# A change to a kernel

A Trainium2 kernel in raw Bass. Each change is traced through the code before it is run; then its result is given, and at the end why.

## The inputs

From the reference program:

~~~python
kernel_name = 'mk_adj_seq_d1_adj_128_027991'
_drawn_inputs = setup_inputs
def setup_inputs(seed: int = 0):
    np.random.seed(seed)
    _w = jnp.asarray
    def _rec_inputs():
        import jax
        import jax.numpy as jnp
        _gk = jax.random.key(seed)
        x = -0.003407 + 1.001 * jax.random.normal(jax.random.fold_in(_gk, 1), (3327, 128), jnp.float32)
        _a = jax.random.bernoulli(jax.random.fold_in(_gk, 2), 0.00120228, (3327, 3327))
        adj = _a.astype(jnp.int32)
        return x, adj
    x, adj = _rec_inputs()
    def _L0_gnn_setup():
        import jax, jax.numpy as jnp
        import numpy as np
        LAYER_IDX = 2
        T = 5
        K = 2
        EXP_DILATION = False
        QUANTILES = (0.25, 0.5, 0.75)
        SELF_RATIO = 0.5
        USE_SELF = True
        RESIDUAL = True
        key = jax.random.key(seed)
        kx, ka, kw = jax.random.split(key, 3)
        N, D = (1024, 128)
        x = jax.random.normal(kx, (N, D), dtype=jnp.float32)
        A = (jax.random.uniform(ka, (N, N)) < 0.05).astype(jnp.int32)
        W = jax.random.normal(kw, (D, D), dtype=jnp.float32) / np.sqrt(D).astype(np.float32)
        b = jnp.zeros((D,), dtype=jnp.float32)
        return {'x': x, 'A': A, 'W': W, 'b': b}
    _L0_gnn_all = _L0_gnn_setup()
    _L0_gnn_in = {k: v for k, v in _L0_gnn_all.items() if k in ('W', 'b', )}
    del _L0_gnn_all
    return {
        "x": x,
        "adj": adj,
        "L0_gnn_W": _L0_gnn_in["W"],
        "L0_gnn_b": _L0_gnn_in["b"],
    }
def setup_inputs(seed=0):
    import zlib
    import numpy as np
    out = dict(_drawn_inputs(seed))
    spreads = {'L0_gnn_b': (0.0, 0.1)}
    factors = {}
    for name, (base, spread) in spreads.items():
        noise = np.random.default_rng([zlib.crc32(name.encode()), seed]).standard_normal(out[name].shape)
        drawn = base * np.exp(spread * noise) if base else spread * noise
        out[name] = jnp.asarray(drawn.astype(out[name].dtype))
    for name, factor in factors.items():
        out[name] = (out[name] * factor).astype(out[name].dtype)
    return out
~~~

## The kernel

This version passes the check below. Parts that the changes do not touch are left out, as marked.

~~~python
from contextlib import ExitStack
import concourse.bass as bass
import numpy as np
from concourse import mybir
F32 = mybir.dt.float32
BF16 = mybir.dt.bfloat16
I32 = mybir.dt.int32
U32 = mybir.dt.uint32
ALU = mybir.AluOpType
ACT = mybir.ActivationFunctionType
AX = mybir.AxisListType
P = 128
D = 128
NT = 26
NP = NT * P
BLOCKS = ((0, 3), (3, 6), (6, 9), (9, 12), (12, 15), (15, 18), (18, 22), (22, 26))
COUNT_FIRST = (7, 12, 14, 18, 19)
NB = len(BLOCKS)
PAIRS = 3
ALONE = 2 * PAIRS
LAST = NB - 1
# ... lines 22 to 27 left out
SW = NP // STRIPS
HW = SW // 2
QW = SW // 4
QSTEP = 256
ID_BITS = 10
KEYS = 8
MID = 16
# ... lines 35 to 37 left out
NDUMMY = NB * P + MID
ROWS = DUMMY + NDUMMY
# ... lines 40 to 46 stand in the diff
def block_of(t):
    return next(b for b, (first, end) in enumerate(BLOCKS) if first <= t < end)
# ... lines 49 to 52 left out
def build(nc, N, x_table, xT_in, adj, wT_in, b, flag_rows, out):
    with ExitStack() as ctx:
        def sb(name, shape, dt):
            return ctx.enter_context(nc.sbuf_tensor(name, shape, dt))
        def psum(name, shape, dt=F32):
            return ctx.enter_context(nc.psum_tensor(name, shape, dt))
        def sem(name):
            return ctx.enter_context(nc.semaphore(name))
# ... lines 61 to 64 left out
        w_pool = sb("w_pool", [P, D], F32)
# ... lines 66 to 70 left out
        ident = sb("ident", [P, P], F32)
        ones_bf = sb("ones_bf", [P, P], BF16)
        ones_f = sb("ones_f", [P, P], F32)
        before, whole = [sb("before", [P, P], BF16)[:]], [sb("whole", [P, P], BF16)[:]]
# ... lines 75 to 83 left out
        dummy_row = sb("dummy_row", [P, NB + 1], F32)
# ... lines 85 to 115 left out
        bound_s = [sb(f"bound_s{i}", [P, 2], F32) for i in range(2)]
# ... lines 117 to 125 left out
        gath_s = [sb(f"gath_s{i}", [P, KEYS, D], F32) for i in range(2)]
# ... lines 127 to 130 left out
        pick = sb("pick", [P, 3, D], F32)
        a_low, a_sum = order[:, 0:4, :], pick[:, 0:2, :]
        agg = sb("agg", [P, NB, D], F32)
        spots = [sb(f"spots{i}", [P, 3 * P], F32) for i in range(2)]
        comb = [sb(f"comb{i}", [P, WIDE * P], F32) for i in range(2)]
        y_sb = sb("y_sb", [P, D], F32)
        res = [sb(f"res{i}", [P, WIDE, D], F32) for i in range(2)]
        mrec = sb("mrec", [MID, 35], F32)
        mwords = sb("mwords", [MID, 32], I32)
# ... lines 140 to 144 left out
        mtop = sb("mtop", [MID, MID], F32)
        mgone = sb("mgone", [MID, 3], F32)
# ... lines 147 to 165 stand in the diff
        bad = sb("bad", [P, NB + 2 * NT], F32)
        bad_t = sb("bad_t", [P, 2, NB], F32)
        places = sb("places", [P, NT, 2], F32)
        negative = sb("negative", [P, 2 * NT], F32)
        slow_sum = sb("slow_sum", [P, 1], F32)
        slow_n = sb("slow_n", [P, 1], I32)
# ... lines 172 to 184 left out
        late_spots = free[:, 0:4 * WIDE * P].rearrange("p (b r) -> p b r", b=4)
        mval = free[:, 4 * WIDE * P:5 * WIDE * P].rearrange("p (g m s) -> p g m s", g=2, m=MID)
# ... lines 187 to 189 left out
        msort = quads_a[:, 0, 0:2, :].rearrange("p g (m s) -> p g m s", s=8)
# ... lines 191 to 198 left out
        def late_at(b):
            return late_pairs[:, b - 2, :] if b < 4 else late_spots[:, b - 4, 0:rows_of(b)]
        ps_w = [[psum(f"ps_w{i}{h}", [P, 512]) for h in range(2)] for i in range(2)]
        ps_place = psum("ps_place", [P, 512])
        ps_out = [psum(f"ps_out{i}", [P, 512]) for i in range(2)]
        ps_comb = psum("ps_comb", [P, 512])
        ps_class = [bank[:, 0:NT].rearrange("p (t c) -> p t c", c=2) for bank in (ps_place, ps_out[1])]
        ps_mid = ps_w[0][0][:, 0:NB]
        ps_mT = ps_w[0][0][:, 256:512]
# ... lines 208 to 216 stand in the diff
        s_step = sem("vector_step")
        s_bzero = sem("bias_rows_cleared")
# ... lines 219 to 224 left out
        s_kept = sem("places_kept")
        s_class = sem("rows_classed")
        s_place = sem("places_counted")
        s_hot = sem("hot_ready")
        s_w = sem("words_filled")
        s_wread = sem("words_read")
        s_ismid = sem("mid_flags_ready")
        s_midsum = sem("mid_flags_summed")
# ... lines 233 to 238 stand in the diff
        s_rows = sem("rows_of_slots_ready")
        s_spots = sem("spots_ready")
        s_near = sem("distances_ready")
        s_spots_late = sem("late_spots_ready")
        s_pads = sem("pads_written")
        s_gath_a = sem("rows_a_gathered")
        s_gath_b = [sem(f"rows_b_gathered{i}") for i in range(2)]
        s_gath_s = [sem(f"rows_alone_gathered{i}") for i in range(2)]
# ... lines 247 to 259 stand in the diff
        s_scat = sem("mid_rows_added")
        s_mkeys = sem("mid_keys_ready")
        s_mspread = sem("mid_keys_spread")
        s_mdiag = sem("mid_weights_ready")
        s_mwide = sem("mid_weights_spread")
# ... lines 265 to 268 left out
        s_slps = sem("slow_count_in_psum")
# ... lines 270 to 273 left out
        s_mval = sem("mid_values_ready")
        s_magg = sem("mid_agg_ready")
        s_myps = sem("mid_y_in_psum")
        s_my = sem("mid_y_ready")
        s_slsum = sem("slow_summed")
        s_sln = sem("slow_count_ready")
# ... lines 280 to 290 left out
        def _(sp):
            def load(t):
                if t >= RING:
                    sp.wait_ge(s_sq, t - RING + 1)
                if t >= IN_FLIGHT:
                    u = t - IN_FLIGHT
                    sp.wait_ge(s_adj[u % RING], 16 * (u // RING + 1))
                sp.dma_start(adj_ring[t % RING][:], adj[t * P:(t + 1) * P, :]).then_inc(s_adj[t % RING], 16)
            def write_out(u):
                first, end = BLOCKS[u]
                sp.wait_ge(s_res, u + 1)
                sp.dma_start(out[first * P:end * P, :].rearrange("(t p) d -> p t d", p=P),
                             res[u % 2][:, 0:end - first, :]).then_inc(s_out[u], 16)
            for t in range(NT):
                load(t)
            sp.dma_start(xT[:, 0:EARLY * P], xT_in[:, 0:EARLY * P]).then_inc(s_xT, 16)
            sp.dma_start(xT[:, EARLY * P:NP], xT_in[:, EARLY * P:NP]).then_inc(s_xT_late, 16)
# ... lines 308 to 315 stand in the diff
                    sp.wait_ge(s_res, LAST + 1)
                else:
# ... lines 318 to 323 stand in the diff
                sp.wait_ge(s_out[LAST], 32)
                sp.wait_ge(s_scat, 16)
                sp.dma_start(flag_rows[0:NP].rearrange("(t p) -> p t", p=P), over_i[:],
                             allow_slow_non_contiguous=True).then_inc(s_slsc, 16)
                sp.wait_ge(s_slbad, 16 * (NB + 1))
                sp.dma_start(slow_row, flag_rows[0:N].rearrange("(a n) -> a n", a=1)).then_inc(s_slin, 16)
                sp.wait_ge(s_slin, 16)
                with sp.Fori(0, N) as r:
                    is_slow = sp.value_load(slow_row[0:1, bass.ds(r, 1)], min_val=0, max_val=1)
                    with sp.If(is_slow > 0):
                        sp.dma_start(a_row[:, 0:N], adj[bass.ds(r, 1), 0:N].broadcast_to([P, N])).then_inc(s_ra, 16)
                        sp.wait_ge(s_ro, 1)
                        sp.sem_clear(s_ro)
                        sp.dma_start(out[bass.ds(r, 1), :].rearrange("a d -> d a"), out_col[:],
                                     allow_slow_non_contiguous=True).then_inc(s_rw, 16)
                        sp.wait_ge(s_rw, 16)
                        sp.sem_clear(s_rw)
            for u in range(LAST):
                sp.wait_ge(s_out[u], 16)
            sp.wait_ge(s_out[LAST], 32)
            sp.wait_ge(s_scat, 16)
        @block.gpsimd
        def _(pool):
            steps = [0]
            def step(ins):
                steps[0] += 1
                ins.then_inc(s_pool_step, 1)
                pool.wait_ge(s_pool_step, steps[0])
# ... lines 352 to 380 left out
            numbers(meta[:, :, 1], [[P, NT]], 0, 0)
            step(numbers(meta[:, :, 2], [[0, NT]], 0, 1))
            nc.gpsimd.sem_inc(s_const, 1)
            step(nc.gpsimd.memset(ident[:], 0.0))
# ... lines 385 to 390 stand in the diff
            numbers(row_nos[:], [[1, WIDE * P]], 1, 0)
            numbers(row_base[:, 0:ALONE + 1], [[3 * P, ALONE + 1]], -1, 0)
            nc.gpsimd.memset(row_base[:, LAST:NB], float(BLOCKS[LAST][0] * P - 1))
            numbers(dummy_row[:], [[P, NB + 1]], DUMMY, 1)
# ... lines 395 to 404 left out
            nc.gpsimd.sem_inc(s_const, 1)
# ... lines 406 to 425 left out
            gather_alone(1)
            pool.wait_ge(s_midx, 1)
# ... lines 428 to 435 stand in the diff
            pool.wait_ge(s_my, 1)
# ... lines 437 to 442 stand in the diff
                flags = flag_rows.rearrange("(r a) -> r a", a=1)
                for c in range(NB + 1):
# ... lines 445 to 450 left out
        def _(act):
# ... lines 452 to 466 left out
            def write_pads(j):
                act.wait_ge(s_first, j - 1)
                nc.scalar.activation(gath_b[j % 2][:, KEYS - 2:KEYS, :], pads[:], ACT.Copy).then_inc(s_pads, 1)
            def comb_copy(b):
                n = rows_of(b)
                act.wait_ge(s_combps, b + 1)
                if b >= 2:
                    act.wait_ge(s_outps, b - 1)
                nc.scalar.activation(comb[b % 2][:, 0:n], ps_comb[:, 0:n], ACT.Copy).then_inc(s_comb, 1)
            def out_copy(b):
# ... lines 477 to 480 left out
                nc.scalar.activation(res[b % 2][:, 0:n, :], ps_out[b % 2][:, 0:n * D].rearrange("p (t d) -> p t d", d=D),
                                     ACT.Copy).then_inc(s_res, 1)
            def find_spots(b):
                at = late_at(b)
                act.wait_ge(s_rows, b // 2 + 1 if b < ALONE else b - PAIRS + 1)
                nc.scalar.activation(at, row_nos[:, 0:rows_of(b)], ACT.Square, bias=row_use[:, b:b + 1],
                                     scale=-1.0).then_inc(s_near, 1)
                act.wait_ge(s_near, b - 1)
                nc.scalar.activation(at, at, ACT.Relu, bias=ones_f[:, 0:1], scale=-1.0).then_inc(s_spots_late, 1)
# ... lines 490 to 494 left out
            for t in range(NT):
# ... lines 496 to 499 left out
                if t == 8:
                    act.wait_ge(s_vconst, 1)
                    for u in range(2):
                        last = nc.scalar.activation(mgath[:, u, :], mid_pads[:], ACT.Copy)
                    last.then_inc(s_mpads, 1)
# ... lines 505 to 509 left out
            find_spots(2)
            find_spots(3)
# ... lines 512 to 520 stand in the diff
            find_spots(7)
            out_copy(3)
# ... lines 523 to 527 left out
            nc.scalar.activation(mspots[:], row_nos[0:MID, :], ACT.Square, bias=mlast[:, 2:3],
                                 scale=-1.0).then_inc(s_mnear, 1)
            act.wait_ge(s_mnear, 1)
            nc.scalar.activation(mspots[:], mspots[:], ACT.Relu, bias=ones_f[0:MID, 0:1],
                                 scale=-1.0).then_inc(s_mspots, 1)
# ... lines 533 to 535 left out
            for sign in range(2):
                for u in range(2):
                    last = nc.scalar.activation(
                        mval[:, sign, :, u * 8:u * 8 + 8],
                        ps_mT[:, u * P:(u + 1) * P].rearrange("p (m s) -> p m s", s=8), ACT.Copy,
                        scale=-1.0 if sign else 1.0)
            last.then_inc(s_mval, 1)
# ... lines 543 to 551 stand in the diff
                                 ACT.Copy).then_inc(s_res, 1)
        @block.tensor
        def _(pe):
            def count_places(t):
                pe.wait_ge(s_class, t + 1)
                b = block_of(t)
                first = BLOCKS[b][0]
                at = place_of(t)
                nc.tensor.matmul(at, level_row, level[:, t, :], start=True, stop=False, skip_group_check=True)
                for u in range(first, t + 1):
                    up = before if u == t else whole
                    if b < ALONE:
                        six = b % 2
                        nc.tensor.matmul(at, up[0], classes[:, u, :], start=False, stop=False, skip_group_check=True)
                        last = nc.tensor.matmul(at[:, six:six + 1], up[1], classes[:, u, 1 - six:2 - six],
                                                start=False, stop=(u == t), skip_group_check=True)
                    else:
                        last = nc.tensor.matmul(at[:, 0:1], up[0], classes[:, u, 0:1], start=False, stop=(u == t),
                                                skip_group_check=True)
                last.then_inc(s_place, 1)
            def number_words(b):
                if b >= 2:
                    pe.wait_ge(s_wread, b - 1)
                for h in range(2):
                    part = slice(h * HW, (h + 1) * HW)
                    nc.tensor.matmul(ps_w[b % 2][h][:, 0:HW], unit_rows[:], word_no[:, part],
                                     start=True, stop=False, skip_group_check=True)
            def fill_words(t):
                b = block_of(t)
                end = t == last_tile(b)
                pe.wait_ge(s_hot, t + 1)
                for s in range(STRIPS):
                    for h in range(2):
                        first = s * SW + h * HW
                        last = nc.tensor.matmul(ps_w[b % 2][h][:, 0:HW], hot[t % 3][:, s, :],
# ... lines 587 to 591 left out
                last.then_inc(s_w, 1)
            def count_mid():
                pe.wait_ge(s_midsum, 1)
                nc.tensor.matmul(ps_mid, before[0], is_mid[:], start=True, stop=False, skip_group_check=True)
                nc.tensor.matmul(ps_mid[:, 1:NB], whole[0], mid_sum[:, 0:NB - 1], start=False, stop=True,
                                 skip_group_check=True).then_inc(s_mplace, 1)
            def collect_mid():
                pe.wait_ge(s_mhot, 1)
                for b in range(NB):
# ... lines 601 to 611 stand in the diff
                else:
                    pe.wait_ge(s_spots_late, b - 1)
                    at = late_at(b)
                if b >= 1:
                    pe.wait_ge(s_comb, b)
                nc.tensor.matmul(ps_comb[:, 0:rows_of(b)], agg[:, b, :], at, start=True, stop=True).then_inc(s_combps, 1)
            def own_part(b):
                first, end = BLOCKS[b]
# ... lines 620 to 626 left out
                if b == 1:
                    pe.wait_ge(s_kept, 1)
                if b >= 2:
                    pe.wait_ge(s_res, b - 1)
                bank = ps_out[b % 2]
# ... lines 632 to 637 left out
            def listed_part(b):
                first, end = BLOCKS[b]
                pe.wait_ge(s_comb, b + 1)
                for t in range(end - first):
                    last = nc.tensor.matmul(ps_out[b % 2][:, t * D:(t + 1) * D], comb[b % 2][:, t * P:(t + 1) * P],
                                            w_pool[:], start=False, stop=True, skip_group_check=True)
                last.then_inc(s_outps, 1)
            last_first, last_end = BLOCKS[LAST]
            def last_bank(t):
                return ps_out[1 - t // 2][:, t % 2 * D:t % 2 * D + D]
            def own_part_last():
                pe.wait_ge(s_res, LAST)
                for h in range(2):
                    nc.tensor.matmul(ps_out[1 - h][:, 0:2 * D], ones_bf[0:3 * SPACE, :],
                                     b_parts[:, 0:2, :].rearrange("p t d -> p (t d)"), start=True, stop=False,
                                     skip_group_check=True)
                for t in range(WIDE):
                    nc.tensor.matmul(last_bank(t), xT[:, (last_first + t) * P:(last_first + t + 1) * P], w_dense[:],
                                     start=False, stop=False, skip_group_check=True)
# ... lines 657 to 671 stand in the diff
                    pe.wait_ge(s_my, 1)
                for t in range(2 * h, 2 * h + 2):
# ... lines 674 to 683 stand in the diff
            pe.wait_ge(s_const, 1)
            count_places(0)
            for t in range(NT):
                if t + 1 < NT and t in COUNT_FIRST:
# ... lines 688 to 712 left out
            turn(5)
            pe.wait_ge(s_mkeys, 1)
# ... lines 715 to 742 stand in the diff
                pe.wait_ge(s_slin, 16)
                with pe.Fori(0, N) as r:
                    is_slow = pe.value_load(slow_row[0:1, bass.ds(r, 1)], min_val=0, max_val=1)
                    with pe.If(is_slow > 0):
                        pe.wait_ge(s_rc, 1)
                        pe.sem_clear(s_rc)
                        nc.tensor.matmul(ps_comb[:, 0:1], wT[:], comb_col[:], start=True, stop=True).then_inc(s_rp, 1)
        @block.vector
        def _(dve):
            v = nc.vector
            steps = [0]
            def did(ins):
                steps[0] += 1
                ins.then_inc(s_step, 1)
                return steps[0]
            def need(n):
                dve.wait_ge(s_step, n)
            def step(ins):
                need(did(ins))
# ... lines 762 to 770 left out
            def prepare():
# ... lines 772 to 791 left out
                dve.sem_inc(s_vconst, 1)
            def place_rows(t):
                dve.wait_ge(s_place, t + 1)
# ... lines 795 to 805 left out
                last.then_inc(s_hot, 1)
            def list_words(b):
# ... lines 808 to 813 left out
                dve.sem_inc(s_wread, 1)
            def find_keys(blocks):
# ... lines 816 to 820 left out
                v.tensor_scalar(is_mid[:, first:end], n, 11.0, 2.0, ALU.is_ge, ALU.mult).then_inc(s_ismid, 1)
# ... lines 822 to 862 left out
            def list_pair(j):
# ... lines 864 to 869 left out
                dve.sem_inc(s_idx_a, 1)
# ... lines 871 to 874 left out
                dve.sem_inc(s_idx_b, 1)
# ... lines 876 to 881 left out
                dve.sem_inc(s_rows, 1)
            def list_alone(i):
# ... lines 884 to 895 left out
                dve.sem_inc(s_rows, 1)
# ... lines 897 to 899 left out
            def place_mid():
                dve.wait_ge(s_mplace, 1)
                v.tensor_tensor(hot_mid[:], slot_code[:, 0:MID].unsqueeze(1).broadcast_to([P, NB, MID]),
                                ps_mid.unsqueeze(2).broadcast_to([P, NB, MID]), ALU.is_equal).then_inc(s_mhot, 1)
                did(v.tensor_scalar(bad_t[:, 1, :], ps_mid, float(MID - OUT_OF_CLASS), None, ALU.is_lt))
            def low_high(dst_lo, dst_hi, a, c):
                if dst_lo is not None:
                    last = v.tensor_tensor(dst_lo, a, c, ALU.min)
                if dst_hi is not None:
                    last = v.tensor_tensor(dst_hi, a, c, ALU.max)
                did(last)
            def layer_done():
                need(steps[0])
            def pool_a(j):
# ... lines 914 to 921 left out
                dve.sem_inc(s_agg_a, 1)
# ... lines 923 to 931 left out
            def merge_quads():
                A, B, S = quads_a, quads_b, merged
# ... lines 934 to 940 left out
            def merge_middle():
                S = merged
                low_high(S[:, 4:6, :], S[:, 6:8, :], S[:, 10:12, :], S[:, 0:2, :])
                layer_done()
            def pool_b_ends():
                S, T = merged, order
                v.tensor_tensor(T[:, 3, :], S[:, 3, :], S[:, 4, :], ALU.max)
                step(v.tensor_tensor(T[:, 0:3, :], S[:, 3:8:2, :], S[:, 4:9:2, :], ALU.min))
            def pool_b_picks(j):
                T = order
# ... lines 951 to 953 left out
                v.tensor_tensor(agg[hi, 2 * j, :], pick[hi, 0, :], pick[hi, 1, :], ALU.add)
                step(v.tensor_tensor(agg[lo, 2 * j + 1, :], pick[lo, 0, :], pick[lo, 1, :], ALU.add))
                dve.sem_inc(s_agg_b, 1)
            def gathered_b(j):
# ... lines 958 to 970 stand in the diff
                v.tensor_copy(res[LAST % 2][:, 2:4, :],
                              ps_out[0][:, 0:2 * D].rearrange("p (t d) -> p t d", d=D)).then_inc(s_res_late, 1)
            for t in range(NT):
# ... lines 974 to 995 left out
                if t == 12:
                    gathered_b(0)
                    sort_pairs(gath_b[0])
                    dve.sem_inc(s_first, 1)
# ... lines 1000 to 1008 left out
                if t == 19:
                    gathered_b(1)
                    sort_pairs(gath_b[1])
                    dve.sem_inc(s_first, 1)
# ... lines 1013 to 1022 left out
                if t == 23:
                    pool_a(2)
                    gathered_b(2)
                    sort_pairs(gath_b[0])
                    dve.sem_inc(s_first, 1)
# ... lines 1028 to 1036 stand in the diff
            list_alone(1)
            place_mid()
            pool_b_picks(2)
            S, T = merged, order
            gath = gath_s[0]
            pg = gath[:].rearrange("p (a c) d -> p a c d", c=2)
            pb = quads_b[:].rearrange("p q (h c) d -> p (q h) c d", c=2)
            qa = quads_a[:].rearrange("p q (h c) d -> p q h (c d)", h=2)
            qb = quads_b[:].rearrange("p q (h c) d -> p q h (c d)", h=2)
            n = mrec[:, 0:1]
# ... lines 1047 to 1059 stand in the diff
            need(g1)
            g2 = did(v.scalar_tensor_tensor(out=mgone[:, 1:2], in0=n, scalar=14.0, in1=mgone[:, 0:1], op0=ALU.is_ge,
                                            op1=ALU.add))
# ... lines 1063 to 1073 left out
            A, B = quads_a, quads_b
# ... lines 1075 to 1102 left out
            dve.sem_inc(s_mkeys, 1)
            counted = did(v.tensor_reduce(mcount[:], mfound[:], AX.X, ALU.add))
            need(both)
            did(v.tensor_tensor(T[:, 3:5, :], S[:, 3:6:2, :], S[:, 4:7:2, :], ALU.max))
# ... lines 1107 to 1150 stand in the diff
            bad_rows = bad[:, NB:].rearrange("p (t c) -> p t c", c=2)
            signs = negative[:].rearrange("p (t c) -> p t c", c=2)
            did(v.tensor_scalar(negative[:], places[:].rearrange("p t c -> p (t c)"), 0.0, None, ALU.is_lt))
            did(v.scalar_tensor_tensor(out=bad_t[:, 0, :], in0=counts, scalar=6.0, in1=valid[:], op0=ALU.is_ge,
# ... lines 1155 to 1159 left out
            v.scalar_tensor_tensor(out=bad_rows[:, first_alone:NT, :], in0=alone_rows,
                                   scalar=float(P - OUT_OF_CLASS), in1=signs[:, first_alone:NT, :],
                                   op0=ALU.is_ge, op1=ALU.mult)
            did(v.tensor_tensor(bad[:, 0:NB], bad_t[:, 0, :], bad_t[:, 1, :], ALU.subtract))
# ... lines 1164 to 1209 stand in the diff
                restart()
                step(v.tensor_copy(flag_t[:], dummy_row[:]))
                step(v.tensor_tensor(flag_t[:, 0:NB], rec[:, :, 1], rec[:, :, 2], ALU.add))
                step(v.tensor_tensor(flag_t[:, 0:NB], flag_t[:, 0:NB], dummy_row[:, 0:NB], ALU.subtract))
# ... lines 1214 to 1280 left out
    N = x.shape[0]
# ... lines 1282 to 1299 left out
    N = x.shape[0]
# ... lines 1301 to 1310 left out
~~~

## The check

Each version is built for the chip and then run in the instruction-level simulator with its race detector on. The run must end, and the outputs must be finite and agree with the reference within bounds. A version can fail by a data race, a semaphore race, a deadlock, NaN or inf, wrong values, a read of memory that it has not written, or a refusal by the build. The simulator fills memory that was never written with NaN and refuses most reads of bytes that still belong to an earlier tile.

## Change 1, to the kernel above

~~~diff
--- before.py
+++ after.py
@@ -40,7 +40,7 @@
 BIG = float(np.finfo(np.float32).max)
 THIRD_HALF = float(np.float32(0.5) * np.float32(1.0 / 3.0))
 UNIT = float(1 << ID_BITS)
-WARM = 24
+WARM = 12
 WARM_LATE = 3
 WIDE = 4
 EARLY = BLOCKS[3][1]
@@ -147,19 +147,20 @@
         mfound = sb("mfound", [MID, MID], F32)
         mcount = sb("mcount", [MID, 1], F32)
         mless2 = sb("mless2", [MID, 1], F32)
-        mvalid = sb("mvalid", [MID, 2], F32)
+        mvalid = sb("mvalid", [MID, 1], F32)
+        medge = sb("medge", [MID, 2], F32)
+        msign = sb("msign", [MID, 3], F32)
         mbad = sb("mbad", [MID, 1], F32)
         moff = sb("moff", [MID, 1], F32)
         mrow = sb("mrow", [MID, 1], U32)
         mlast = sb("mlast", [MID, 4], F32)
         mkeys = sb("mkeys", [MID, MID], F32)
-        mdiag = sb("mdiag", [MID, 2, MID], F32)
+        mweigh = sb("mweigh", [MID, 7], F32)
+        mdiag = sb("mdiag", [MID, 5, MID], F32)
         msel = sb("msel", [P, 2, 8], F32)
         midx_f = sb("midx_f", [P, 2], F32)
         midx = sb("midx", [P, 2], U32)
         mgath = sb("mgath", [P, 2, D], F32)
-        mwt = sb("mwt", [P, 4, MID], F32)
-        mscale = sb("mscale", [P, MID], F32)
         mpart = sb("mpart", [P, MID, 5], F32)
         maggT = sb("maggT", [P, MID], F32)
         my = sb("my", [MID, D], F32)
@@ -208,9 +209,8 @@
         ps_mrec = ps_w[0][1][0:MID, 0:35]
         ps_my = ps_w[0][1][0:MID, 128:128 + D]
         ps_slow = ps_place[:, 96:97]
-        ps_y = ps_w[1][0][:, 0:D]
         ps_mkeys = ps_place[:, 64:64 + MID]
-        ps_mn = ps_w[0][1][:, 256:256 + 2 * MID]
+        ps_mn = ps_w[0][1][:, 256:256 + 5 * MID].rearrange("p (q m) -> p q m", m=MID)
         s_const = sem("pool_constants_ready")
         s_vconst = sem("vector_constants_ready")
         s_pool_step = sem("pool_step")
@@ -233,6 +233,7 @@
         s_mplace = sem("mid_places_counted")
         s_mhot = sem("mid_hot_ready")
         s_mrec = sem("mid_rows_collected")
+        s_mcopy = sem("mid_rows_copied")
         s_idx_a = sem("indices_a_ready")
         s_idx_b = sem("indices_b_ready")
         s_idx_s = sem("indices_alone_ready")
@@ -247,13 +248,12 @@
         s_first = sem("slots_b_read")
         s_agg_a = sem("agg_a_ready")
         s_agg_b = sem("agg_b_ready")
-        s_agg_s = sem("agg_alone_ready")
-        s_picks = sem("last_values_picked")
+        s_agg_s = sem("agg_last_ready")
+        s_picks = sem("values_alone_picked")
         s_res_late = sem("last_half_of_out_ready")
         s_combps = sem("comb_in_psum")
         s_comb = sem("comb_ready")
-        s_yps = sem("last_sums_in_psum")
-        s_y = sem("last_sums_ready")
+        s_comb_late = sem("last_half_of_comb_ready")
         s_outps = sem("out_in_psum")
         s_res = sem("out_ready")
         s_out = [sem(f"out_written{b}") for b in range(NB)]
@@ -308,8 +308,6 @@
             sp.dma_start(b_col[:], b.rearrange("(d a) -> d a", a=1)).then_inc(s_b_in, 16)
             for u in range(LAST):
                 write_out(u)
-            sp.wait_ge(s_sln, 1)
-            n_slow = sp.value_load(slow_n[0:1, 0:1], min_val=0, max_val=N)
             for h in range(2):
                 at = (BLOCKS[LAST][0] + 2 * h) * P
                 if h == 0:
@@ -318,6 +316,8 @@
                     sp.wait_ge(s_res_late, 1)
                 sp.dma_start(out[at:at + 2 * P, :].rearrange("(t p) d -> p t d", p=P),
                              res[LAST % 2][:, 2 * h:2 * h + 2, :]).then_inc(s_out[LAST], 16)
+            sp.wait_ge(s_sln, 1)
+            n_slow = sp.value_load(slow_n[0:1, 0:1], min_val=0, max_val=N)
             with sp.If(n_slow > 0):
                 for u in range(LAST):
                     sp.wait_ge(s_out[u], 16)
@@ -385,6 +385,10 @@
             nc.gpsimd.affine_select(out=ident[:], in_=ident[:], compare_op=ALU.not_equal, fill=1.0, base=0,
                                     pattern=[[-1, P]], channel_multiplier=1)
             nc.gpsimd.memset(ones_f[:], 1.0)
+            for k in range(2):
+                nc.gpsimd.memset(medge[:, k:k + 1], 15.0 - 2 * k)
+            for k in range(3):
+                nc.gpsimd.memset(msign[:, k:k + 1], 1.0 if k == 1 else -1.0)
             numbers(slot_no[:], [[1, MID]], 0, 0)
             for s in range(STRIPS):
                 nc.gpsimd.memset(bit_mask[:, s:s + 1], (1 << (ID_BITS + s)) + (1 << ID_BITS) - 1)
@@ -428,8 +432,6 @@
             pool.wait_ge(s_mpads, 1)
             for u in range(2):
                 gather(mgath, midx, u, s_mgath)
-            pool.wait_ge(s_sln, 1)
-            n_slow = pool.value_load(slow_n[0:1, 0:1], min_val=0, max_val=N)
             for b in range(LAST):
                 pool.wait_ge(s_out[b], 16)
             pool.wait_ge(s_mrow, 1)
@@ -437,6 +439,8 @@
             nc.gpsimd.indirect_dma_start(
                 out, bass.IndirectOffsetOnAxis(ap=mrow[:], axis=0), my[:], None,
                 bounds_check=ROWS - 1, oob_is_err=True, compute_op=ALU.add).then_inc(s_scat, 16)
+            pool.wait_ge(s_sln, 1)
+            n_slow = pool.value_load(slow_n[0:1, 0:1], min_val=0, max_val=N)
             with pool.If(n_slow > 0):
                 pool.wait_ge(s_slsc, 16)
                 pool.wait_ge(s_slidx, 1)
@@ -512,9 +516,16 @@
             find_spots(4)
             find_spots(5)
             find_spots(6)
+            act.wait_ge(s_place, NT)
+            for k in range(2):
+                last = nc.scalar.activation(places[:, k:NT:2, :], ps_class[k], ACT.Copy)
+            last.then_inc(s_kept, 1)
             comb_copy(1)
             out_copy(0)
             out_copy(1)
+            act.wait_ge(s_mrec, 1)
+            nc.scalar.activation(mrec[:], ps_mrec, ACT.Copy)
+            nc.scalar.activation(mwords[:], ps_mrec[:, 3:35], ACT.Copy, scale=UNIT).then_inc(s_mcopy, 1)
             comb_copy(2)
             out_copy(2)
             comb_copy(3)
@@ -543,9 +554,7 @@
             act.wait_ge(s_myps, 1)
             nc.scalar.activation(my[:], ps_my, ACT.Copy).then_inc(s_my, 1)
             act.wait_ge(s_combps, NB)
-            nc.scalar.activation(comb[LAST % 2][:, 0:P], ps_comb[:, 0:P], ACT.Copy).then_inc(s_comb, 1)
-            act.wait_ge(s_yps, 1)
-            nc.scalar.activation(y_sb[:], ps_y, ACT.Copy).then_inc(s_y, 1)
+            nc.scalar.activation(comb[LAST % 2][:, 0:2 * P], ps_comb[:, 0:2 * P], ACT.Copy).then_inc(s_comb, 1)
             act.wait_ge(s_outps, LAST + 1)
             act.wait_ge(s_out[LAST - 2], 16)
             nc.scalar.activation(res[LAST % 2][:, 0:2, :], ps_out[1][:, 0:2 * D].rearrange("p (t d) -> p t d", d=D),
@@ -601,11 +610,8 @@
                     last = nc.tensor.matmul(ps_mrec, hot_mid[:, b, :], rec[:, b, :], start=(b == 0), stop=(b == NB - 1))
                 last.then_inc(s_mrec, 1)
             def turn(b):
-                if b < ALONE:
-                    pe.wait_ge(s_agg_a, b // 2 + 1)
-                    pe.wait_ge(s_agg_b, b // 2 + 1)
-                else:
-                    pe.wait_ge(s_agg_s, b - ALONE + 1)
+                pe.wait_ge(s_agg_a, b // 2 + 1)
+                pe.wait_ge(s_agg_b, b // 2 + 1)
                 if b < 2:
                     pe.wait_ge(s_spots, b + 1)
                     at = spots[b][:]
@@ -657,15 +663,20 @@
             def keep_busy(n):
                 for _ in range(n):
                     nc.tensor.matmul(ps_w[1][1][:, 0:HW], ones_bf[:], sq_ring[0][:, 0:HW], start=True, stop=True)
-            def turn_last():
-                pe.wait_ge(s_comb, LAST)
+            def turn_alone():
+                pe.wait_ge(s_spots_late, ALONE - 1)
+                pe.wait_ge(s_comb, ALONE)
                 for k, part in enumerate((order[:, 1, :], pick[:, 0, :], pick[:, 1, :])):
                     pe.wait_ge(s_picks, k + 1)
-                    last = nc.tensor.matmul(ps_comb[:, 0:P], part, ident[:], start=(k == 0), stop=(k == 2))
+                    last = nc.tensor.matmul(ps_comb[:], part, late_at(ALONE), start=(k == 0), stop=(k == 2))
                 last.then_inc(s_combps, 1)
-            def weigh_last():
-                pe.wait_ge(s_comb, NB)
-                nc.tensor.matmul(ps_y, comb[LAST % 2][:, 0:P], w_pool[:], start=True, stop=True).then_inc(s_yps, 1)
+            def turn_last():
+                pe.wait_ge(s_spots_late, LAST - 1)
+                pe.wait_ge(s_comb, LAST)
+                pe.wait_ge(s_agg_s, 1)
+                for h, bank in enumerate((ps_comb, ps_w[1][0])):
+                    nc.tensor.matmul(bank[:, 0:2 * P], agg[:, LAST, :], late_spots[:, 3, 2 * h * P:(2 * h + 2) * P],
+                                     start=True, stop=True).then_inc(s_combps, 1)
             def long_part(h):
                 if h == 0:
                     pe.wait_ge(s_mspots, 1)
@@ -674,10 +685,12 @@
                     nc.tensor.matmul(last_bank(t), mspots[:, t * P:(t + 1) * P], my[:], start=False, stop=False,
                                      skip_group_check=True)
             def listed_part_last():
-                pe.wait_ge(s_spots_late, LAST - 1)
-                pe.wait_ge(s_y, 1)
                 for t in range(WIDE):
-                    last = nc.tensor.matmul(last_bank(t), late_spots[:, 3, t * P:(t + 1) * P], y_sb[:], start=False,
+                    if t == 0:
+                        pe.wait_ge(s_comb, NB)
+                    if t == 2:
+                        pe.wait_ge(s_comb_late, 1)
+                    last = nc.tensor.matmul(last_bank(t), comb[LAST % 2][:, t * P:(t + 1) * P], w_pool[:], start=False,
                                             stop=True, skip_group_check=True)
                     if t % 2:
                         last.then_inc(s_outps, 1)
@@ -715,28 +728,27 @@
             nc.tensor.matmul(ps_mkeys, spread[:], mkeys[:], start=True, stop=True).then_inc(s_mspread, 1)
             listed_part(5)
             own_part(6)
+            turn_alone()
             pe.wait_ge(s_mdiag, 1)
-            nc.tensor.matmul(ps_mn, ones_f[0:MID, :], mdiag[:].rearrange("p a m -> p (a m)"), start=True,
-                             stop=True).then_inc(s_mwide, 1)
-            turn(6)
+            nc.tensor.matmul(ps_w[0][1][:, 256:256 + 5 * MID], ones_f[0:MID, :],
+                             mdiag[:].rearrange("p q m -> p (q m)"), start=True, stop=True).then_inc(s_mwide, 1)
             listed_part(6)
-            pe.wait_ge(s_slsum, 1)
-            nc.tensor.matmul(ps_slow, ones_f[:], slow_sum[:], start=True, stop=False)
-            nc.tensor.matmul(ps_slow, ones_f[0:MID, :], mbad[:], start=False, stop=True).then_inc(s_slps, 1)
-            own_part_last()
             pe.wait_ge(s_mgath, 32)
             for u in range(2):
                 last = nc.tensor.transpose(ps_mT[:, u * P:(u + 1) * P], mgath[:, u, :], ident[:])
             last.then_inc(s_mT, 1)
+            own_part_last()
             keep_busy(WARM)
             pe.wait_ge(s_magg, 1)
             nc.tensor.matmul(ps_my, maggT[:], wT[:], start=True, stop=True).then_inc(s_myps, 1)
             keep_busy(WARM_LATE)
+            for h in range(2):
+                long_part(h)
             turn_last()
-            long_part(0)
-            weigh_last()
-            long_part(1)
             listed_part_last()
+            pe.wait_ge(s_slsum, 1)
+            nc.tensor.matmul(ps_slow, ones_f[:], slow_sum[:], start=True, stop=False)
+            nc.tensor.matmul(ps_slow, ones_f[0:MID, :], mbad[:], start=False, stop=True).then_inc(s_slps, 1)
             pe.wait_ge(s_sln, 1)
             n_slow = pe.value_load(slow_n[0:1, 0:1], min_val=0, max_val=N)
             with pe.If(n_slow > 0):
@@ -958,13 +970,19 @@
                 dve.wait_ge(s_gath_b[j % 2], KEYS * 16 * (j // 2 + 1))
             def pick_last():
                 S, T = merged, order
+                dve.wait_ge(s_combps, ALONE + 1)
                 v.tensor_tensor(T[:, 3:5, :], S[:, 3:6:2, :], S[:, 4:7:2, :], ALU.max)
-                v.tensor_tensor(T[:, 0:3, :], S[:, 3:8:2, :], S[:, 4:9:2, :], ALU.min).then_inc(s_picks, 1)
-                dve.wait_ge(s_picks, 1)
-                v.scalar_tensor_tensor(out=pick[:, 0, :], in0=T[:, 0, :], scalar=bound_s[1][:, 0:1],
-                                       in1=T[:, 3, :], op0=ALU.max, op1=ALU.min).then_inc(s_picks, 1)
+                step(v.tensor_tensor(T[:, 0:3, :], S[:, 3:8:2, :], S[:, 4:9:2, :], ALU.min))
+                first = did(v.scalar_tensor_tensor(out=pick[:, 0, :], in0=T[:, 0, :], scalar=bound_s[1][:, 0:1],
+                                                   in1=T[:, 3, :], op0=ALU.max, op1=ALU.min))
                 v.scalar_tensor_tensor(out=pick[:, 1, :], in0=T[:, 4, :], scalar=bound_s[1][:, 1:2],
-                                       in1=T[:, 2, :], op0=ALU.max, op1=ALU.min).then_inc(s_picks, 1)
+                                       in1=T[:, 2, :], op0=ALU.max, op1=ALU.min)
+                need(first)
+                step(v.tensor_tensor(pick[:, 2, :], pick[:, 0, :], T[:, 1, :], ALU.add))
+                v.tensor_tensor(agg[:, LAST, :], pick[:, 2, :], pick[:, 1, :], ALU.add).then_inc(s_agg_s, 1)
+            def copy_comb_half():
+                dve.wait_ge(s_combps, NB + 1)
+                v.tensor_copy(comb[LAST % 2][:, 2 * P:4 * P], ps_w[1][0][:, 0:2 * P]).then_inc(s_comb_late, 1)
             def copy_last_half():
                 dve.wait_ge(s_outps, LAST + 2)
                 dve.wait_ge(s_out[LAST - 2], 16)
@@ -1028,9 +1046,6 @@
                 if t == 24:
                     sort_quads()
                     merge_quads()
-            for k in range(2):
-                last = v.tensor_copy(places[:, k:NT:2, :], ps_class[k])
-            last.then_inc(s_kept, 1)
             merge_middle()
             pool_b_ends()
             list_words(7)
@@ -1047,13 +1062,10 @@
             flat = mcodes[:].rearrange("p w s -> p (w s)")
             dve.wait_ge(s_gath_s[0], KEYS * 16)
             did(v.tensor_tensor(pb[:, :, 0, :], pg[:, :, 0, :], pg[:, :, 1, :], ALU.min))
-            dve.wait_ge(s_mrec, 1)
-            step(v.tensor_copy(mrec[:], ps_mrec))
-            whole = did(v.tensor_scalar(mwords[:], mrec[:, 3:35], UNIT, None, ALU.mult))
+            dve.wait_ge(s_mcopy, 1)
             g1 = did(v.tensor_scalar(mgone[:, 0:1], n, 12.0, 5.0, ALU.is_ge, ALU.add))
             v.tensor_scalar(mless2[:], n, -2.0, None, ALU.add)
             pairs = did(v.tensor_tensor(pb[:, :, 1, :], pg[:, :, 0, :], pg[:, :, 1, :], ALU.max))
-            need(whole)
             coded = did(v.tensor_tensor(mcodes[:], mwords[:].unsqueeze(2).broadcast_to([MID, 32, STRIPS]),
                                         bit_mask[0:MID, :].unsqueeze(1).broadcast_to([MID, 32, STRIPS]),
                                         ALU.bitwise_and))
@@ -1107,44 +1119,72 @@
             need(counted)
             checked = did(v.scalar_tensor_tensor(out=mvalid[:, 0:1], in0=mcount[:], scalar=mgone[:, 2:3],
                                                  in1=mless2[:], op0=ALU.subtract, op1=ALU.is_equal))
-            v.tensor_scalar(mdiag[:, 0, :], ident[0:MID, 0:MID], n, None, ALU.mult)
             row = did(v.tensor_tensor(mlast[:, 0:1], mrec[:, 1:2], mrec[:, 2:3], ALU.add))
-            ends = did(v.tensor_tensor(T[:, 0:3, :], S[:, 3:8:2, :], S[:, 4:9:2, :], ALU.min))
+            v.tensor_tensor(T[:, 0:3, :], S[:, 3:8:2, :], S[:, 4:9:2, :], ALU.min).then_inc(s_picks, 1)
             need(checked)
-            scaled = did(v.tensor_scalar(mvalid[:, 1:2], mvalid[:, 0:1], THIRD_HALF, None, ALU.mult))
+            scaled = did(v.tensor_scalar(mweigh[:, 4:7], msign[:], mvalid[:, 0:1], THIRD_HALF, ALU.mult, ALU.mult))
             did(v.scalar_tensor_tensor(out=mbad[:], in0=n, scalar=11.0, in1=mvalid[:, 0:1], op0=ALU.is_ge,
                                        op1=ALU.subtract))
+            need(scaled)
+            fourth = did(v.scalar_tensor_tensor(out=mweigh[:, 0:4:2], in0=medge[:], scalar=n, in1=mweigh[:, 5:7],
+                                                op0=ALU.is_le, op1=ALU.mult))
             need(row)
             early = did(v.scalar_tensor_tensor(out=mlast[:, 1:2], in0=mlast[:, 0:1], scalar=float(BLOCKS[LAST][0] * P),
                                                in1=mvalid[:, 0:1], op0=ALU.is_lt, op1=ALU.mult))
             inside = did(v.scalar_tensor_tensor(out=mlast[:, 2:3], in0=mlast[:, 0:1],
                                                 scalar=float(1 - BLOCKS[LAST][0] * P), in1=mvalid[:, 0:1], op0=ALU.add,
                                                 op1=ALU.mult))
+            need(fourth)
+            weighed = did(v.tensor_tensor(mweigh[:, 1:4:2], mweigh[:, 5:7], mweigh[:, 0:4:2], ALU.subtract))
             did(v.tensor_tensor(moff[:], mlast[:, 0:1], dummy_row[0:MID, NB:NB + 1], ALU.subtract))
-            need(ends)
-            did(v.scalar_tensor_tensor(out=pick[:, 0, :], in0=T[:, 0, :], scalar=bound_s[0][:, 0:1],
-                                       in1=T[:, 3, :], op0=ALU.max, op1=ALU.min))
-            need(scaled)
-            step(v.tensor_scalar(mdiag[:, 1, :], ident[0:MID, 0:MID], mvalid[:, 1:2], None, ALU.mult))
-            dve.sem_inc(s_mdiag, 1)
-            picked = did(v.scalar_tensor_tensor(out=pick[:, 1, :], in0=T[:, 4, :], scalar=bound_s[0][:, 1:2],
-                                                in1=T[:, 2, :], op0=ALU.max, op1=ALU.min))
+            dve.wait_ge(s_picks, 1)
+            v.scalar_tensor_tensor(out=pick[:, 0, :], in0=T[:, 0, :], scalar=bound_s[0][:, 0:1],
+                                   in1=T[:, 3, :], op0=ALU.max, op1=ALU.min).then_inc(s_picks, 1)
+            need(weighed)
+            v.tensor_tensor(mdiag[:], ident[0:MID, 0:MID].unsqueeze(1).broadcast_to([MID, 5, MID]),
+                            mweigh[:, 0:5].unsqueeze(2).broadcast_to([MID, 5, MID]), ALU.mult).then_inc(s_mdiag, 1)
+            v.scalar_tensor_tensor(out=pick[:, 1, :], in0=T[:, 4, :], scalar=bound_s[0][:, 1:2],
+                                   in1=T[:, 2, :], op0=ALU.max, op1=ALU.min).then_inc(s_picks, 1)
             need(early)
             v.scalar_tensor_tensor(out=mrow[:], in0=moff[:], scalar=mlast[:, 1:2],
                                    in1=dummy_row[0:MID, NB:NB + 1], op0=ALU.mult, op1=ALU.add).then_inc(s_mrow, 1)
             need(inside)
             dve.sem_inc(s_mlast, 1)
-            need(picked)
-            summed = did(v.tensor_tensor(pick[:, 2, :], pick[:, 0, :], pick[:, 1, :], ALU.add))
             dve.wait_ge(s_mspread, 1)
             chosen = did(v.tensor_tensor(msel[:], ps_mkeys.rearrange("p (u c) -> p u c", c=8),
                                          own_slot[:].unsqueeze(1).broadcast_to([P, 2, 8]), ALU.mult))
-            need(summed)
-            v.tensor_tensor(agg[:, ALONE, :], pick[:, 2, :], T[:, 1, :], ALU.add).then_inc(s_agg_s, 1)
             need(chosen)
             chosen = did(v.tensor_reduce(midx_f[:], msel[:], AX.X, ALU.add))
             need(chosen)
             v.tensor_copy(midx[:], midx_f[:]).then_inc(s_midx, 1)
+            dve.wait_ge(s_gath_s[1], KEYS * 16)
+            pg = gath_s[1][:].rearrange("p (a c) d -> p a c d", c=2)
+            low_high(pb[:, :, 0, :], pb[:, :, 1, :], pg[:, :, 0, :], pg[:, :, 1, :])
+            layer_done()
+            low_high(qa[:, :, 0, :], qa[:, :, 1, :], qb[:, :, 0, :], qb[:, :, 1, :])
+            layer_done()
+            low_high(B[:, :, 1, :], B[:, :, 2, :], A[:, :, 1, :], A[:, :, 2, :])
+            layer_done()
+            low_high(S[:, 3:11:7, :], S[:, 1:9:7, :], B[:, 0, 1:3, :], B[:, 1, 1:3, :])
+            low_high(S[:, 11, :], None, A[:, 0, 3, :], A[:, 1, 3, :])
+            low_high(None, S[:, 0, :], A[:, 0, 0, :], A[:, 1, 0, :])
+            layer_done()
+            low_high(S[:, 4:6, :], S[:, 6:8, :], S[:, 10:12, :], S[:, 0:2, :])
+            layer_done()
+            dve.wait_ge(s_mval, 1)
+            for m in range(MID):
+                for sign in range(2):
+                    last = v.max(msort[:, sign, m, :], mval[:, sign, m, :])
+            did(last)
+            layer_done()
+            dve.wait_ge(s_mwide, 1)
+            v.tensor_tensor(mpart[:, :, 0:4].rearrange("p m (s c) -> p s m c", c=2), msort[:, :, :, 4:6],
+                            ps_mn[:, 0:4, :].rearrange("p (s c) m -> p s m c", c=2), ALU.mult)
+            did(v.tensor_tensor(mpart[:, :, 4], msort[:, 1, :, 7], ps_mn[:, 4, :], ALU.mult))
+            layer_done()
+            v.tensor_reduce(maggT[:], mpart[:], AX.X, ALU.add).then_inc(s_magg, 1)
+            pick_last()
+            dve.wait_ge(s_kept, 1)
             counts = rec[:, :, 0]
             first_alone = BLOCKS[ALONE][0]
             pair_rows, alone_rows = places[:, 0:first_alone, :], places[:, first_alone:NT, :]
@@ -1164,46 +1204,10 @@
             layer_done()
             did(v.tensor_tensor(over_i[:], bad_rows[:, :, 0], bad_rows[:, :, 1], ALU.add))
             v.tensor_reduce(slow_sum[:], bad[:], AX.X, ALU.add).then_inc(s_slsum, 1)
-            dve.wait_ge(s_gath_s[1], KEYS * 16)
-            pg = gath_s[1][:].rearrange("p (a c) d -> p a c d", c=2)
-            low_high(pb[:, :, 0, :], pb[:, :, 1, :], pg[:, :, 0, :], pg[:, :, 1, :])
-            layer_done()
-            low_high(qa[:, :, 0, :], qa[:, :, 1, :], qb[:, :, 0, :], qb[:, :, 1, :])
-            dve.wait_ge(s_mwide, 1)
-            did(v.tensor_copy(mscale[:], ps_mn[:, MID:2 * MID]))
-            layer_done()
-            low_high(B[:, :, 1, :], B[:, :, 2, :], A[:, :, 1, :], A[:, :, 2, :])
-            for q, (edge, op) in enumerate(((13.0, ALU.is_ge), (13.0, ALU.is_lt), (15.0, ALU.is_lt), (15.0, ALU.is_ge))):
-                last = v.scalar_tensor_tensor(out=mwt[:, q, :], in0=ps_mn[:, 0:MID], scalar=edge,
-                                              in1=mscale[:], op0=op, op1=ALU.mult)
-            did(last)
-            layer_done()
+            copy_comb_half()
+            copy_last_half()
             dve.wait_ge(s_slps, 1)
             v.tensor_copy(slow_n[:], ps_slow).then_inc(s_sln, 1)
-            low_high(S[:, 3:11:7, :], S[:, 1:9:7, :], B[:, 0, 1:3, :], B[:, 1, 1:3, :])
-            low_high(S[:, 11, :], None, A[:, 0, 3, :], A[:, 1, 3, :])
-            low_high(None, S[:, 0, :], A[:, 0, 0, :], A[:, 1, 0, :])
-            layer_done()
-            low_high(S[:, 4:6, :], S[:, 6:8, :], S[:, 10:12, :], S[:, 0:2, :])
-            layer_done()
-            dve.wait_ge(s_mval, 1)
-            for m in range(MID):
-                for sign in range(2):
-                    last = v.max(msort[:, sign, m, :], mval[:, sign, m, :])
-            did(last)
-            layer_done()
-            for q, (sign, at, part) in enumerate(((1, 4, 0), (1, 5, 1), (0, 5, 2), (0, 4, 3))):
-                if sign:
-                    v.scalar_tensor_tensor(out=mpart[:, :, q], in0=msort[:, 1, :, at], scalar=-1.0,
-                                           in1=mwt[:, part, :], op0=ALU.mult, op1=ALU.mult)
-                else:
-                    v.tensor_tensor(mpart[:, :, q], msort[:, 0, :, at], mwt[:, part, :], ALU.mult)
-            did(v.scalar_tensor_tensor(out=mpart[:, :, 4], in0=msort[:, 1, :, 7], scalar=-1.0,
-                                       in1=mscale[:], op0=ALU.mult, op1=ALU.mult))
-            layer_done()
-            v.tensor_reduce(maggT[:], mpart[:], AX.X, ALU.add).then_inc(s_magg, 1)
-            pick_last()
-            copy_last_half()
             dve.wait_ge(s_sln, 1)
             n_slow = dve.value_load(slow_n[0:1, 0:1], min_val=0, max_val=N)
             with dve.If(n_slow > 0):
~~~

### Trace

1. Diff in order. WARM becomes 12. `mvalid` shrinks; `medge`, `msign` and `mweigh` are new; `mdiag` is [16,5,16]; `mwt` and `mscale` go. `ps_y` goes and `ps_mn` is 80 columns of `ps_w[0][1]`. `s_mcopy` and `s_comb_late` replace `s_yps` and `s_y`. SP and Pool read `slow_n` later. Pool fills `medge` and `msign`. ACT takes the `places` copies, the `mrec`/`mwords` copies and half of the last comb. PE gets `turn_alone`, a two-bank `turn_last`, and moved transposes, `own_part_last` and `ps_slow`. DVE changes `pick_last`, the weights, `mpart` and the position of the bad-row block, and adds `copy_comb_half`.

2. Are the new constants written before use? Pool writes `medge` = [15, 13] and `msign` = [-1, 1, -1] beside `ones_f` and ahead of the second `sem_inc(s_const, 1)`. The DVE wait in `prepare` is left out, but `bit_mask` and `dummy_row`, built later in the same stretch, are read by DVE too. Nothing printed breaks this.

3. Weights. `scaled` gives mweigh[4:7] = [-s, +s, -s]. `fourth` writes columns 0 and 2: (15<=n)·s and (13<=n)·(-s). `weighed` writes columns 1 and 3: s·(n<15) and -s·(n<13). `need(scaled)`, `need(fourth)` and `need(weighed)` order the chain.
Old terms: sign 0 at 4 with n>=15; sign 0 at 5 with n<15; minus sign 1 at 4 with n>=13; minus sign 1 at 5 with n<13; minus sign 1 at 7. New `mpart` has s=0,c=0 with q0; s=0,c=1 with q1; s=1,c=0 with q2; s=1,c=1 with q3; and q4 = -s. All five agree.

4. Shapes. `mdiag` is 80 columns per partition, the matmul output is 256:336 of a 512-column bank, and `ones_f[0:MID, :]` spreads it to 128 partitions. The first `mpart` product has one PSUM input and views [P,2,16,2] on all three operands, three free dimensions. The scalar operands page names three 3-D patterns for `tensor_tensor`; partitions are a separate channel count on the SBUF page, so three free steps fit.

5. `mrec` on ACT. `act.wait_ge(s_mrec, 1)` precedes both copies, and the second increments `s_mcopy`. ACT is strict FIFO, so the first copy is covered, the same shape as `last.then_inc(s_mpads, 1)`. DVE waits `s_mcopy` before reading `n` and `mwords`. The scaled conversion to int32 is of exact integers as before. PE writes `ps_mn` in that bank only after `s_mdiag`, which descends from `s_mcopy`, so no bank overlap. `ps_my` follows `s_magg`, after DVE finished `ps_mn`.

6. Can the `mrec` copies stall ACT? They stand after `out_copy(1)` and before `comb_copy(2)`. PE must call `collect_mid` before anything needing `s_comb` 3. Its call lies in left-out lines. What it waits for, `s_mhot`, comes from `place_mid`, before `pool_b_picks(2)`, with no ACT dependence printed. No cycle is visible; the PE position cannot be checked.

7. `places` on ACT. `act.wait_ge(s_place, NT)` is 26, then banks `ps_place` and `ps_out[1]` are read. PE's `own_part(1)` waits `s_kept`, so its overwrite follows. PE's `ps_mkeys` write into `ps_place` follows `s_mkeys`, which follows `s_mcopy`, later than these copies on ACT. The reader waits `dve.wait_ge(s_kept, 1)`.
Does DVE read the same bank at the same time? `place_rows(25)` waits for the same 26, and its body is left out; it presumably reads tile 25's counts. The PSUM page says that even two reads by different engines on one bank and quadrant collide on silicon. ACT first passes `find_spots(6)`, which needs `s_rows` 4 from `list_alone(0)`, whose call is left out. If that call comes before `place_rows(25)`, nothing printed separates the reads. The bytes are not written, so no ordinary data race arises; whether the detector counts read against read is not shown. This remains open.

8. `turn_alone`. It waits `s_spots_late` 5 (find_spots 2 to 6 give five), `s_comb` 6 and `s_picks` 1, 2, 3. DVE increments `s_picks` on T[0:3], pick 0 and pick 1. T[3:5] is covered by `need(checked)`. The three products accumulate order 1 + pick 0 + pick 1 times the spots, the old aggregate after spreading. `s_combps` reaches 7, which `comb_copy(6)` needs.
`pick_last` overwrites T and `pick` after `s_combps` 7, so PE's reads are finished. The later network writes `quads` and `merged`, which PE does not read.

9. `turn_last`. It waits `s_spots_late` 6, `s_comb` 7 and `s_agg_s` 1. Inside `pick_last`, `step` covers T, `need(first)` covers pick 0, and the step on pick 2 also covers the earlier pick 1. The two halves raise `s_combps` to 8 and 9. ACT waits 8 and reads `ps_comb`; DVE waits 9 and reads `ps_w[1][0]`. These are distinct banks, and PE is already past both.
Overwriting `comb[1]` is safe against `listed_part(5)`, since PE matmuls finish in order. `listed_part_last` waits `s_comb` 8 and `s_comb_late` 1. `keep_busy` writes `ps_w[1][1]`, a different bank.

10. Output banks. `own_part_last` waits `s_res` 7. `long_part` follows it and waits `s_my`. Tiles 0 and 1 use `ps_out[1]`, tiles 2 and 3 use `ps_out[0]`. `s_outps` becomes 8 then 9; ACT and DVE wait exactly those. While ACT reads the first, PE writes the second.

11. Late waits. DVE: mdiag, midx, second network, `s_mval`, `s_mwide`, `s_magg`, `pick_last`, `s_kept`, bad rows, comb half, last half, `s_slps`. PE: `turn_alone`, mdiag, `listed_part(6)`, transposes, own, `ps_my`, long, `turn_last`, listed, slow. Transposes no longer wait for the bad rows. `ps_slow` needs `s_slsum`, issued before the comb copy. `slow_n` follows `s_slps`. No printed edge points backward.

12. SP and Pool. SP sends both halves before waiting `s_sln`; `s_res` and `s_res_late` do not need it. Pool's scatter needs the earlier outputs, `s_mrow` and `s_my`, none of which needs SP's value load. In the slow branch the waits for `s_scat` still follow an issued scatter.

13. Weighing. Values, counts and the late cycle hold. The riskiest access is ACT's read of `ps_out[1]` beside a possible DVE read by `place_rows(25)`; its writes are closed by `act.wait_ge(s_place, NT)` and PE's `s_kept` wait, but the read pairing is not closed by a printed line. Second is the unseen place of `collect_mid`. A pass is forecast, with a bank conflict as the chief alternative.

Verdict before the run: it passes the check (chance of passing: 66 in 100).

### Result

The version failed with a data race.

~~~text
PsumBankConflict: PSUM bank conflict (core 0): Activation READ(ps_out1) and the earlier DVE READ(ps_out1) both use PSUM bank 6, partitions 0-31, and nothing orders them: the earlier instruction is DVE instruction #279 and engine Activation is only synchronized with DVE instructions through #270.
Prior Instruction I-1899 : DVE TensorScalarPtr wait:S[words_filled]>=23 out=[dt.bfloat16@hot1_set:[[512, 128], [1, 512]]] in=[dt.float32@slot_code_set:[[128, 128], [0, 4], [1, 128]], dt.float32@ps_out1_set+24:[[512, 128], [1, 1]], dt.float32@strip_unit_set:[[4, 128], [1, 4], [0, 128]]] op0=AluOpType.is_equal reverse0=False op1=AluOpType.mult reverse1=False apply_transpose=False is_tensor_scalar_addr=False is_scalar_tensor_tensor=True is_tensor_tensor_scan=False negate_second_output=False  update:S[hot_ready]++1
Current Instruction I-714 : ACT Activation out=[dt.float32@places_set+2:[[52, 128], [4, 13], [1, 2]]] in=[dt.float32@ps_out1_set:[[512, 128], [1, 26]], 0, 1, 0] func=ActivationFunctionType.Copy  update:S[places_kept]++1
~~~

## Trying a fix

Step 7 found this fault. Activation I-714 is the `places` copy of `ps_out1`; DVE I-1899 (#279) reads column 24 there, tile 25, and raises `hot_ready`. Activation knows DVE only through #270. Waiting for `s_hot` at 26 supplies the missing order.

~~~diff
--- before.py
+++ after.py
@@ -518,4 +518,5 @@
             find_spots(6)
             act.wait_ge(s_place, NT)
+            act.wait_ge(s_hot, NT)
             for k in range(2):
                 last = nc.scalar.activation(places[:, k:NT:2, :], ps_class[k], ACT.Copy)
~~~

`s_hot` rises once per tile, as `fill_words` shows, so 26 follows the reported read and DVE's earlier reads of both count banks. The wait could deadlock if tile 25 needed a later ACT step, but count 26 of `s_place` was already required and the old DVE copies also stood behind that tile. The left-out order on PE and a second, hidden conflict remain the main risks; a pass is likely. Chance of passing: 85 in 100.

The patched version failed with a data race.

~~~text
RaceCondition: Single-core race (core 0)
READ(moff) without proper synchronization with prior op WRITE(moff) which is DVE instruction #358, but this READ is only synchronized with DVE instructions through #357.
Prior Instruction I-2031 : DVE TensorTensor out=[dt.float32@moff_set:[[1, 16], [1, 1]]] in=[dt.float32@mlast_set:[[4, 16], [1, 1]], dt.float32@dummy_row_set+8:[[9, 16], [1, 1]]] op=AluOpType.subtract  update:S[vector_step]++1
[cut]
~~~

### A second try, on top of the first

The bank conflict is gone; another race that it hid now shows. DVE #358, I-2031, writes `moff` and raises `vector_step`; a later read is ordered only through #357. The message is cut before the reader, which by the printed lines is the `mrow` product with `in0=moff[:]`. `weighed` stands directly before `moff`, so `need(weighed)` reaches exactly #357, and `need(early)` an older count. The two waits behind picks rise to `s_picks` 1 only, from the `T[:, 0:3, :]` minimum ahead of `moff`. Before the change, `step` on the second `mdiag` product waited past `moff`; the change removed that step. The repair tried here waits for `moff` itself before `mrow`. Its count also covers `early` and `inside`, so it replaces `need(early)`. The other printed chains, `mweigh`, `pick` and `mpart`, each wait for their last writer.

~~~diff
--- before.py
+++ after.py
@@ -1138,5 +1138,5 @@
             need(fourth)
             weighed = did(v.tensor_tensor(mweigh[:, 1:4:2], mweigh[:, 5:7], mweigh[:, 0:4:2], ALU.subtract))
-            did(v.tensor_tensor(moff[:], mlast[:, 0:1], dummy_row[0:MID, NB:NB + 1], ALU.subtract))
+            off = did(v.tensor_tensor(moff[:], mlast[:, 0:1], dummy_row[0:MID, NB:NB + 1], ALU.subtract))
             dve.wait_ge(s_picks, 1)
             v.scalar_tensor_tensor(out=pick[:, 0, :], in0=T[:, 0, :], scalar=bound_s[0][:, 0:1],
@@ -1147,5 +1147,5 @@
             v.scalar_tensor_tensor(out=pick[:, 1, :], in0=T[:, 4, :], scalar=bound_s[0][:, 1:2],
                                    in1=T[:, 2, :], op0=ALU.max, op1=ALU.min).then_inc(s_picks, 1)
-            need(early)
+            need(off)
             v.scalar_tensor_tensor(out=mrow[:], in0=moff[:], scalar=mlast[:, 1:2],
                                    in1=dummy_row[0:MID, NB:NB + 1], op0=ALU.mult, op1=ALU.add).then_inc(s_mrow, 1)
~~~

`need(off)` stands directly before the `mrow` instruction and waits for the step of `moff`, later than that of `early`, so both inputs are complete. The wait is on an instruction already issued by DVE, so it adds no deadlock, and no semaphore total changes. The remaining risk is a further race in the reordered tail: the removed `need(whole)` and step on `mrec` may have covered left-out lines, and the value comparison has not been reached. Chance of passing: 80 in 100.

The patched version passed the check.

The run confirms both waits under the race detector and the value check; neither hunk was tested alone in a passing version, and the patched version was not run on a chip. It cures both faults. ACT's `places` copies give up overlap with tile 25's `place_rows`. "The two waits behind picks" is false: one `dve.wait_ge(s_picks, 1)` follows `moff` before `mrow`. The first try's deadlock forecast leans on left-out PE order.

## Why change 1 failed

The deciding rule is in the Trainium skill's PSUM page: two different engines on one bank and quadrant collide, a ScalarE read against a VectorE read included. `s_place` counts PE, and its 26th increment releases both readers, so it orders neither behind the other. In the passing kernel the copies ran on DVE itself, after the tile loop. A chip would raise `PSUM_COLLISION` and could return wrong values whenever the two reads overlap in time.

The second rule is that program order on DVE does not finish a write before a later read. The reader needs a wait for a count that includes the writer, or an explicit drain between the two; the cumulative `step` before `mrow` was such a wait until the change.

The trace in hindsight. Step 7 found the pair and the bank but left it open: "whether the detector counts read against read is not shown". The PSUM page it cited already makes that pair an error. The printed `dve.wait_ge(s_place, t + 1)` and `last.then_inc(s_hot, 1)` show that `s_place` at 26 does not mean that DVE has finished `place_rows(25)`. Step 13 then forecast a pass over an unordered pair.

The trace did not follow `moff`; step 3's waits do order the weight chain, but they do not cover `moff`. To find it, the removed `step` had to be read as a wait for every counted instruction before it, and each later reader checked for a wait of its own. The patched version has that wait in `need(off)`.

To carry over. When a PSUM read moves to another engine, check that a semaphore orders it before or after each access that the other engine makes to the same bank and quadrant; a producer's increment that releases both readers does not. When a cumulative `step` is replaced by a semaphore of its own, look for the later reads that it had covered.
